# A change to a kernel

A Trainium2 kernel in Tile. Each change is traced through the code before it is run; then its result is given, and at the end why.

## The inputs

The reference program's inputs, by name, type and shape:

~~~text
x: float32 [64, 32, 256]
ctx_512: float32 [64, 257, 128]
L0_xattn_Wq: float32 [256, 1024]
L0_xattn_Wk: float32 [128, 1024]
L0_xattn_Wv: float32 [128, 1024]
L0_xattn_Wo: float32 [1024, 256]
L0_xattn_bo: float32 [256]
L0_attn_Wq: float32 [256, 256]
L0_attn_bq: float32 [256]
L0_attn_Wk: float32 [256, 256]
L0_attn_bk: float32 [256]
L0_attn_Wv: float32 [256, 256]
L0_attn_bv: float32 [256]
L0_attn_Wo: float32 [256, 256]
L0_attn_bo: float32 [256]
L0_attn_nrope_freq: float32 [1]
L0_ffn_Wr: float32 [8, 256]
L0_ffn_br: float32 [8]
L0_ffn_Wl1: float32 [8, 256, 1024]
L0_ffn_bl1: float32 [8, 1024]
L0_ffn_Wl2: float32 [8, 512, 256]
L0_ffn_bl2: float32 [8, 256]
L0_ffn_biases_N: float32 [8]
~~~

## The kernel

This version passes the check below.

~~~python
import math
from contextlib import ExitStack
import concourse.bass as bass
import concourse.tile as tile
from concourse import mybir
from concourse.masks import make_identity
from concourse._compat import with_exitstack
FP = mybir.dt.float32
U32 = mybir.dt.uint32
AF = mybir.ActivationFunctionType
ALU = mybir.AluOpType
AX = mybir.AxisListType
PSUM = bass.MemoryType.PSUM
P = 128
D = 256
TOK = 2048
NT = TOK // P
SEQ = 32
NB = 64
KVD = 128
M = 257
MC = 2
ML = MC * P
XH = 16
HD = 64
AH = 4
NE = 8
HID = 512
CAP = TOK
RW = D + NE + 1
NBK = (2 * TOK) // P + NE - 1
W1LEN = 2 * 2 * HID + 8
W2LEN = 5 * D
EARLY = 6
LATE = NBK - EARLY
LANES = 3
LIKELY = (34 - EARLY, 36 - EARLY)
EPS = 1e-5
BASE = 10000.0
MIN_L = 1.0 - 17 / 100.0
SDT_L = (BASE - MIN_L * BASE) * 2.0
FAR = 64
ANGLE = 2.0 * math.pi / (SEQ - 1)
QK_SCALE = HD**-0.5
@with_exitstack
def block_kernel(
    ctx: ExitStack,
    tc: tile.TileContext,
    x: bass.AP,
    ctx_t: bass.AP,
    ctx_a: bass.AP,
    ctx_last: bass.AP,
    xwq: bass.AP,
    xwk_t: bass.AP,
    xwv: bass.AP,
    xwo: bass.AP,
    xbo: bass.AP,
    awqkv: bass.AP,
    abqkv: bass.AP,
    awo: bass.AP,
    abo: bass.AP,
    freq: bass.AP,
    wr_t: bass.AP,
    br: bass.AP,
    bias_n: bass.AP,
    wall1: bass.AP,
    wall2: bass.AP,
    out: bass.AP,
):
    nc = tc.nc
    SP = mybir.EngineType.SP
    ctx.enter_context(tc.manual_schedule(engines={SP, mybir.EngineType.PE}))
    const = ctx.enter_context(tc.tile_pool(name="const", bufs=1))
    ps = ctx.enter_context(tc.tile_pool(name="ps", bufs=3, space=PSUM))
    ident = const.tile([P, P], FP, name="ident")
    make_identity(nc, ident)
    minus_half = const.tile([P, 1], FP, name="minus_half")
    nc.gpsimd.memset(minus_half, -0.5)
    zero = const.tile([P, 1], FP, name="zero")
    nc.gpsimd.memset(zero, 0.0)
    expert_id = const.tile([P, NE], FP, name="expert_id")
    nc.gpsimd.iota(
        expert_id, [[1, NE]], base=0, channel_multiplier=0, allow_small_or_imprecise_dtypes=True
    )
    def load(dst, src):
        nc.sync.dma_start(out=dst, in_=src)
    xs = {}
    xbo_bc = const.tile([P, D], FP, name="xbo_bc")
    xwq_sb = const.tile([P, 2, XH * HD], FP, name="xwq_sb")
    xwk_sb = const.tile([P, XH // 2, KVD], FP, name="xwk_sb")
    xwv_sb = const.tile([P, XH * HD], FP, name="xwv_sb")
    xwo_sb = const.tile([P, XH // 2, D], FP, name="xwo_sb")
    last_sb = const.tile([P, NB], FP, name="last_sb")
    def pool(name, bufs):
        return ctx.enter_context(tc.tile_pool(name=name, bufs=bufs))
    kvp = pool("kv", 2)
    xrp = pool("xr", 8)
    def load_tokens(t):
        xs[t] = xrp.tile([P, D], FP, tag="x", name=f"x{t}")
        load(xs[t], x[t * P : (t + 1) * P, :])
    def load_context(t):
        kv = kvp.tile([P, W1LEN], FP, tag="kv", name=f"kv{t}")
        kvT = kv[:, : 4 * M].rearrange("p (b m) -> p b m", b=4)
        kvA = kv[:, 4 * M : 4 * M + 4 * ML].rearrange("p (b c d) -> p b c d", b=4, c=MC)
        load(kvT, ctx_t[:, 4 * t : 4 * t + 4, :])
        load(kvA, ctx_a[:, 4 * t : 4 * t + 4, :, :])
        return kvT, kvA
    base = const.tile([P, 1], FP, name="base")
    for t in range(2):
        load_tokens(t)
    for i in range(4):
        w = slice(4 * HD * i, 4 * HD * (i + 1))
        load(xwq_sb[:, :, w], xwq[:, w].rearrange("(c p) k -> p c k", p=P))
        load(xwk_sb[:, 2 * i : 2 * i + 2, :], xwk_t[w, :].rearrange("(c p) k -> p c k", p=P))
    context0 = load_context(0)
    load(xwv_sb, xwv)
    load(last_sb, ctx_last)
    load(xwo_sb, xwo.rearrange("(c p) k -> p c k", p=P))
    for t in range(2, 4):
        load_tokens(t)
    load(xbo_bc, xbo.partition_broadcast(P))
    awqkv_sb = const.tile([P, 2, 3 * D], FP, name="awqkv_sb")
    awo_sb = const.tile([P, 2, D], FP, name="awo_sb")
    abqkv_bc = const.tile([P, 3 * D], FP, name="abqkv_bc")
    abo_bc = const.tile([P, D], FP, name="abo_bc")
    wr_sb = const.tile([P, 2, NE], FP, name="wr_sb")
    br_bc = const.tile([P, NE], FP, name="br_bc")
    bn_bc = const.tile([P, NE], FP, name="bn_bc")
    load(awqkv_sb, awqkv.rearrange("(c p) k -> p c k", p=P))
    load(abqkv_bc, abqkv.partition_broadcast(P))
    load(awo_sb, awo.rearrange("(c p) k -> p c k", p=P))
    load(abo_bc, abo.partition_broadcast(P))
    load(wr_sb, wr_t.rearrange("(c p) k -> p c k", p=P))
    load(br_bc, br.partition_broadcast(P))
    load(bn_bc, bias_n.partition_broadcast(P))
    cos = const.tile([P, 1, 16], FP, name="cos")
    sin = const.tile([P, 1, 16], FP, name="sin")
    routed = tc.dram_tile([NE * CAP, RW], FP, name="routed")
    qp = pool("q", 2)
    pp = pool("p", 2)
    ptp = pool("pt", 2)
    wk = pool("wk", 2)
    sm = pool("sm", 4)
    xp = pool("xp", 3)
    tb = pool("tb", 1)
    def bank(shape, name):
        return ps.tile([P] + shape, FP, tag="a", name=name)
    def normed(t, name, xn=None, pinned=False):
        st = sm.tile([P, 6], FP, tag="st", name=f"st{name}{t}")
        mv = sm.tile([P, 2], FP, tag="mv", name=f"mv{name}{t}")
        first = nc.vector.bn_stats(st, xs[t])
        if pinned:
            tc.keep_in_program_order(first)
        nc.vector.bn_aggr(mv, st)
        ve = sm.tile([P, 1], FP, tag="ve", name=f"ve{name}{t}")
        nc.vector.tensor_scalar(ve, mv[:, 1:2], EPS, None, ALU.add)
        rstd = sm.tile([P, 1], FP, tag="rstd", name=f"rstd{name}{t}")
        nc.gpsimd.tensor_tensor(rstd, ve, minus_half, ALU.pow)
        if xn is None:
            xn = wk.tile([P, D], FP, tag="xn", name=f"xn{name}{t}")
        nc.vector.tensor_scalar(xn, xs[t], mv[:, 0:1], rstd, ALU.subtract, ALU.mult)
        return xn
    def transposed(dst, src, n, name):
        pt = bank([n, P], f"tr{name}")
        for k in range(n):
            nc.tensor.transpose(pt[:, k, :], src[:, k * P : (k + 1) * P], ident)
        nc.scalar.copy(dst, pt)
    u_last = tc.dram_tile([4, NB * 4, D], FP, name="u_last")
    def last_rows():
        v_last = wk.tile([P, XH // 2, NB], FP, tag="v_last", bufs=1, name="v_last")
        pv = bank([XH // 2, NB], "pv")
        for m in range(XH // 2):
            nc.tensor.matmul(
                pv[:, m, :], xwv_sb[:, m * P : (m + 1) * P], last_sb, start=True, stop=True
            )
        nc.scalar.copy(v_last, pv)
        yield
        u_all = wk.tile([P, XH, 4, SEQ], FP, tag="cT", name="u_all")
        u_all = u_all.rearrange("p (a h) b n -> p a (h b n)", a=2)
        u_sb = [u_all[:, par, :].rearrange("p (m d) -> p m d", d=D) for par in range(2)]
        for half in range(2):
            pu = [bank([2, D], f"pu{half}_{par}") for par in range(2)]
            for i in range(2):
                for mm in range(2):
                    m = 4 * half + 2 * i + mm
                    for par in range(2):
                        r = par * HD
                        nc.tensor.matmul(
                            pu[par][mm * NB : (mm + 1) * NB, i, :],
                            v_last[r : r + HD, m, :],
                            xwo_sb[r : r + HD, m, :],
                            start=True,
                            stop=True,
                        )
            nc.vector.tensor_copy(u_sb[0][:, 2 * half : 2 * half + 2, :], pu[0])
            nc.scalar.copy(u_sb[1][:, 2 * half : 2 * half + 2, :], pu[1])
            yield
        for h4 in range(4):
            r = h4 // 2 * NB
            load(
                u_last[h4].rearrange("(s g) d -> s g d", g=4),
                u_sb[h4 % 2][r : r + NB, :, :],
            )
    def load_last(t):
        for h4 in range(4):
            load(
                u_ring[t % 3][h4 * 32 : h4 * 32 + 16, :],
                u_last[h4, 16 * t : 16 * t + 16, :],
            )
    queries = {}
    def cross_queries(c):
        xqT = wk.tile([P, 2, 2 * P], FP, tag="xqT", name=f"xqT{c}")
        xns = [normed(2 * c + j, "q", pinned=(c == 1)) for j in range(2)]
        yield
        for j in range(2):
            transposed(xqT[:, :, j * P : (j + 1) * P], xns[j], 2, f"q{2 * c + j}")
        qh = wk.tile([P, XH // 2, 2 * P], FP, tag="qh", bufs=1, name=f"qh{c}")
        q = qp.tile([P, 8, XH, SEQ], FP, tag="q", name=f"q{c}")
        queries[c] = q
        def of_heads(i):
            pq = [bank([2, 8, SEQ], f"pq{c}_{i}_{par}") for par in range(2)]
            for mm in range(2):
                m = 2 * i + mm
                for par in range(2):
                    r = par * HD
                    nc.tensor.matmul(
                        pq[par][:, mm, :, :].rearrange("p b n -> p (b n)"),
                        xwk_sb[r : r + HD, m, :],
                        qh[r : r + HD, m, :],
                        start=True,
                        stop=True,
                    )
            for par in range(2):
                dst = q[:, :, 4 * i + par : 4 * i + par + 3 : 2, :]
                dst = dst.rearrange("p b h n -> p h b n")
                if par:
                    nc.scalar.copy(dst, pq[par])
                else:
                    nc.vector.tensor_copy(dst, pq[par])
        for i in range(4):
            yield
            pq = bank([2, 2 * P], f"pqh{c}_{i}")
            for mm in range(2):
                m = 2 * i + mm
                for k in range(2):
                    nc.tensor.matmul(
                        pq[:, mm, :],
                        xwq_sb[:, k, m * P : (m + 1) * P],
                        xqT[:, k, :],
                        start=(k == 0),
                        stop=(k == 1),
                    )
            nc.scalar.mul(qh[:, 2 * i : 2 * i + 2, :], pq, QK_SCALE)
            if i:
                yield
                of_heads(i - 1)
        yield
        of_heads(3)
    def cross_probs(t, b, kvT):
        qb = queries[t // 2][:, 4 * (t % 2) + b, :, :].rearrange("p h n -> p (h n)")
        sums = sm.tile([P, 4], FP, tag="sums", name=f"sums{t}_{b}")
        inv = sm.tile([P, 4], FP, tag="inv", name=f"inv{t}_{b}")
        pr = pp.tile([P, 4, M], FP, tag="pr", name=f"pr{t}_{b}")
        probs[t, b] = pr
        for g in range(4):
            s = ps.tile([P, M], FP, tag="s", name=f"s{t}_{b}_{g}")
            nc.tensor.matmul(
                s, qb[:, g * P : (g + 1) * P], kvT[:, b, :], start=True, stop=True
            )
            nmx = sm.tile([P, 1], FP, tag="nmx", name=f"nmx{t}_{b}_{g}")
            nc.vector.tensor_reduce(nmx, s, AX.X, ALU.max, negate=True)
            nc.scalar.activation(
                pr[:, g, :], s, AF.Exp, bias=nmx, accum_out=sums[:, g : g + 1]
            )
            if g % 2:
                two = slice(g - 1, g + 1)
                nc.vector.reciprocal(inv[:, two], sums[:, two])
                for i in (g - 1, g):
                    nc.vector.tensor_scalar(
                        pr[:, i, :ML], pr[:, i, :ML], inv[:, i : i + 1], None, ALU.mult
                    )
            if g < 3:
                yield
        last = p_last[t % 2][b]
        nc.vector.tensor_tensor(last[:, 4 * b : 4 * b + 4], pr[:, :, ML], inv, ALU.mult)
    def probs_transposed(t, b, j, pr, pts):
        tp = ps.tile([P, 4 * P], FP, tag="t", bufs=2, name=f"tp{t}_{b}_{j}")
        for g in range(4):
            nc.tensor.transpose(
                tp[:, g * P : (g + 1) * P], pr[:, g, j * P : (j + 1) * P], ident
            )
        pt = ptp.tile([P, 4 * P], FP, tag=f"pt{j}", name=f"pt{t}_{b}_{j}")
        nc.scalar.copy(pt, tp)
        pts.append(pt)
    def cross_mix(t, b, pts, kvA, cT):
        pa = bank([4 * P], f"pa{t}_{b}")
        for j in range(MC):
            nc.tensor.matmul(
                pa, kvA[:, b, j, :], pts[j], start=(j == 0), stop=(j == MC - 1)
            )
        nc.scalar.copy(cT[:, :, b, :], pa.rearrange("p (h n) -> p h n", n=SEQ))
    def cross_output(t, cT, lastT, ut):
        xb = wk.tile([P, D], FP, tag="xb", name=f"xb{t}")
        nc.gpsimd.tensor_tensor(xb, xs[t], xbo_bc, ALU.add)
        ov = wk.tile([P, XH // 2, P], FP, tag="ov", bufs=1, name=f"ov{t}")
        for half in range(2):
            pv = bank([4, P], f"pov{t}_{half}")
            for i in range(4):
                m = 4 * half + i
                for par in range(2):
                    h = 2 * m + par
                    nc.tensor.matmul(
                        pv[par * HD : (par + 1) * HD, i, :],
                        xwv_sb[:, h * HD : (h + 1) * HD],
                        cT[:, h, :, :].rearrange("p b n -> p (b n)"),
                        start=True,
                        stop=True,
                    )
            if half:
                nc.scalar.copy(ov[:, 4:, :], pv)
            else:
                nc.vector.tensor_copy(ov[:, :4, :], pv)
        yield
        po = bank([D], f"po{t}")
        nc.tensor.matmul(
            po, lastT.rearrange("p b n -> p (b n)"), ut, start=True, stop=False
        )
        for m in range(XH // 2):
            nc.tensor.matmul(
                po, ov[:, m, :], xwo_sb[:, m, :], start=False, stop=(m == XH // 2 - 1)
            )
            if m == 3:
                yield
        nc.vector.tensor_tensor(xs[t], po, xb, ALU.add)
    def self_attention(t, xn):
        xaT = wk.tile([P, 2, P], FP, tag="xaT", name=f"xaT{t}")
        transposed(xaT, xn, 2, f"s{t}")
        yield
        qkv = wk.tile([P, 3 * D], FP, tag="qkv", name=f"qkv{t}")
        for lo, hi in ((0, 512), (512, 768)):
            pq = bank([hi - lo], f"pqkv{t}_{lo}")
            for k in range(2):
                nc.tensor.matmul(
                    pq, xaT[:, k, :], awqkv_sb[:, k, lo:hi], start=(k == 0), stop=(k == 1)
                )
            nc.vector.tensor_tensor(qkv[:, lo:hi], pq, abqkv_bc[:, lo:hi], ALU.add)
        yield
        heads = qkv[:, : 2 * D].rearrange("p (h d) -> p h d", d=HD)
        x1, x2 = heads[:, :, 32:48], heads[:, :, 48:64]
        cb, sb = cos.to_broadcast([P, 2 * AH, 16]), sin.to_broadcast([P, 2 * AH, 16])
        x1s = wk.tile([P, 2 * AH, 16], FP, tag="x1s", name=f"x1s{t}")
        x2s = wk.tile([P, 2 * AH, 16], FP, tag="x2s", name=f"x2s{t}")
        tc.keep_in_program_order(nc.vector.tensor_tensor(x1s, x1, sb, ALU.mult))
        nc.vector.tensor_tensor(x2s, x2, sb, ALU.mult)
        nc.vector.tensor_tensor(x1, x1, cb, ALU.mult)
        nc.vector.tensor_tensor(x2, x2, cb, ALU.mult)
        nc.vector.tensor_tensor(x1, x1, x2s, ALU.subtract)
        nc.vector.tensor_tensor(x2, x2, x1s, ALU.add)
        yield
        qkT = wk.tile([P, 4, P], FP, tag="qkT", name=f"qkT{t}")
        transposed(qkT, qkv, 4, f"qk{t}")
        yield
        sc = wk.tile([P, 2, 2, SEQ], FP, tag="sc", name=f"sc{t}")
        mx = sm.tile([P, 2, 2, 1], FP, tag="amx", name=f"amx{t}")
        for par in range(2):
            pss = bank([2, SEQ], f"pss{t}_{par}")
            r = par * HD
            for hh in range(2):
                for b in range(4):
                    nc.tensor.matmul(
                        pss[b * SEQ : (b + 1) * SEQ, hh, :],
                        qkT[r : r + HD, hh, b * SEQ : (b + 1) * SEQ],
                        qkT[r : r + HD, 2 + hh, b * SEQ : (b + 1) * SEQ],
                        start=True,
                        stop=True,
                    )
            nc.vector.tensor_reduce(mx[:, par, :, :], pss, AX.X, ALU.max)
            nc.vector.tensor_tensor(
                sc[:, par, :, :],
                pss,
                mx[:, par, :, :].to_broadcast([P, 2, SEQ]),
                ALU.subtract,
            )
        scf = sc.rearrange("p a h s -> p (a h) s")
        pr = wk.tile([P, AH, SEQ], FP, tag="apr", name=f"apr{t}")
        nc.scalar.activation(pr, scf, AF.Exp, bias=zero, scale=QK_SCALE)
        sums = sm.tile([P, AH, 1], FP, tag="asums", name=f"asums{t}")
        nc.vector.tensor_reduce(sums, pr, AX.X, ALU.add)
        inv = sm.tile([P, AH, 1], FP, tag="ainv", name=f"ainv{t}")
        nc.vector.reciprocal(inv, sums)
        nc.vector.tensor_tensor(pr, pr, inv.to_broadcast([P, AH, SEQ]), ALU.mult)
        dg = diag[t % 2]
        for b in range(4):
            r = slice(b * SEQ, (b + 1) * SEQ)
            nc.vector.transpose(dg[r, :, r], pr[r, :, :])
        yield
        pot = bank([2, P], f"pot{t}")
        for h in range(AH):
            par, hh = h % 2, h // 2
            nc.tensor.matmul(
                pot[par * HD : (par + 1) * HD, hh, :],
                qkv[:, 2 * D + h * HD : 2 * D + (h + 1) * HD],
                dg[:, par * 2 + hh, :],
                start=True,
                stop=True,
            )
        oT = wk.tile([P, 2, P], FP, tag="oT", name=f"oT{t}")
        nc.scalar.copy(oT, pot)
        yield
        xb = wk.tile([P, D], FP, tag="xb", name=f"axb{t}")
        nc.gpsimd.tensor_tensor(xb, xs[t], abo_bc, ALU.add)
        po = bank([D], f"apo{t}")
        for k in range(2):
            nc.tensor.matmul(po, oT[:, k, :], awo_sb[:, k, :], start=(k == 0), stop=(k == 1))
        nc.vector.tensor_tensor(xs[t], po, xb, ALU.add)
        queue = nc.sync if t < NT - 2 else nc.gpsimd
        queue.dma_start(out=out[t * P : (t + 1) * P, :], in_=xs[t])
    def route(t, xr):
        nc.gpsimd.tensor_copy(xr[:, RW - 1 : RW], token[:, t : t + 1])
        xT = wk.tile([P, 2, P], FP, tag="xrT", name=f"xrT{t}")
        transposed(xT, xr, 2, f"r{t}")
        yield
        pr = bank([NE], f"pr{t}")
        for k in range(2):
            nc.tensor.matmul(pr, xT[:, k, :], wr_sb[:, k, :], start=(k == 0), stop=(k == 1))
        sc = sm.tile([P, NE], FP, tag="rsc", name=f"rsc{t}")
        nc.vector.tensor_tensor(sc, pr, br_bc, ALU.add)
        sel = sm.tile([P, NE], FP, tag="rsel", name=f"rsel{t}")
        nc.vector.tensor_tensor(sel, sc, bn_bc, ALU.add)
        top = sm.tile([P, 8], FP, tag="rtop", name=f"rtop{t}")
        nc.vector.max(top, sel)
        idx = sm.tile([P, 8], U32, tag="ridx", name=f"ridx{t}")
        nc.vector.max_index(idx, top, sel)
        idf = sm.tile([P, 2, 1], FP, tag="ridf", name=f"ridf{t}")
        nc.vector.tensor_copy(idf[:, :, 0], idx[:, 0:2])
        two = sm.tile([P, 2, NE], FP, tag="rtwo", name=f"rtwo{t}")
        nc.vector.tensor_tensor(
            two, expert_id2, idf.to_broadcast([P, 2, NE]), ALU.is_equal
        )
        both = sm.tile([P, NE], FP, tag="rboth", name=f"rboth{t}")
        nc.vector.tensor_tensor(both, two[:, 0, :], two[:, 1, :], ALU.add)
        nmx = sm.tile([P, 1], FP, tag="rnmx", name=f"rnmx{t}")
        nc.vector.tensor_reduce(nmx, sc, AX.X, ALU.max, negate=True)
        ex = sm.tile([P, NE], FP, tag="rex", name=f"rex{t}")
        nc.scalar.activation(ex, sc, AF.Exp, bias=nmx)
        nc.vector.tensor_tensor(ex, ex, both, ALU.mult)
        tot = sm.tile([P, 1], FP, tag="rtot", name=f"rtot{t}")
        nc.vector.tensor_reduce(tot, ex, AX.X, ALU.add)
        inv = sm.tile([P, 1], FP, tag="rinv", name=f"rinv{t}")
        nc.vector.reciprocal(inv, tot)
        ew = xr[:, D : D + NE]
        nc.vector.tensor_scalar(ew, ex, inv, None, ALU.mult)
        yield
        pk = bank([NE], f"pk{t}")
        nc.tensor.matmul(pk, before, both, start=True, stop=False)
        nc.tensor.matmul(pk, ones, seen, start=False, stop=True)
        at = sm.tile([P, 1, NE], FP, tag="rat", name=f"rat{t}")
        nc.vector.tensor_tensor(at[:, 0, :], pk, region[:, 0, :], ALU.add)
        nc.vector.tensor_tensor(seen, seen, both, ALU.add)
        nc.vector.tensor_tensor(two, two, at.to_broadcast([P, 2, NE]), ALU.mult)
        slot = sm.tile([P, 2], FP, tag="rslot", name=f"rslot{t}")
        nc.vector.tensor_reduce(slot, two, AX.X, ALU.add)
        slots = sm.tile([P, 2], U32, tag="rslots", name=f"rslots{t}")
        nc.vector.tensor_copy(slots, slot)
        for k in range(2):
            nc.gpsimd.indirect_dma_start(
                out=routed[:, :],
                out_offset=bass.IndirectOffsetOnAxis(ap=slots[:, k : k + 1], axis=0),
                in_=xr,
                in_offset=None,
            )
    def rest(t, cT, lastT, ut):
        yield from cross_output(t, cT, lastT, ut)
        xn = normed(t, "s")
        yield
        yield from self_attention(t, xn)
        xr = wk.tile([P, RW], FP, tag="xr", name=f"xr{t}")
        normed(t, "r", xr[:, 0:D])
        yield
        yield from route(t, xr)
    def small(shape, name, dt=FP):
        return tb.tile([P] + shape, dt, name=name)
    def counted(name):
        pc = bank([NE], f"pc_{name}")
        nc.tensor.matmul(pc, ones, seen, start=True, stop=True)
        count = small([1, NE], f"count_{name}")
        nc.vector.tensor_copy(count[:, 0, :], pc)
        return count
    def in_blocks(count, more, name):
        rounded = small([NE], f"rounded_{name}", U32)
        nc.vector.tensor_scalar(rounded, count[:, 0, :], float(more), None, ALU.add)
        whole = small([NE], f"whole_{name}", U32)
        nc.vector.tensor_scalar(whole, rounded, 7, None, ALU.logical_shift_right)
        blocks = small([1, NE], f"blocks_{name}")
        nc.vector.tensor_copy(blocks[:, 0, :], whole)
        return blocks
    def up_to(blocks, name):
        by = tb.tile([P, NE, NE], FP, tag="up_to", name=f"up_to_by_{name}")
        nc.vector.tensor_tensor(by, upto, blocks.to_broadcast([P, NE, NE]), ALU.mult)
        last = small([1, NE], f"up_to_{name}")
        nc.vector.tensor_reduce(last[:, 0, :], by, AX.X, ALU.add)
        return last
    def over_blocks(op, a, b, name):
        n = max(a.shape[1], b.shape[1])
        by = tb.tile([P, n, NE], FP, tag="by", bufs=2, name=f"{name}_by")
        nc.vector.tensor_tensor(by, a, b, op)
        total = small([n, 1], name)
        nc.vector.tensor_reduce(total, by, AX.X, ALU.add)
        return by, total
    lanes = []
    def lane_of_queries(i):
        flat = qp.tile([P, 8, XH, SEQ], FP, tag="q", name=f"lane{i}")
        flat = flat.rearrange("p a h n -> p (a h n)")
        lanes.append((flat[:, :W1LEN], flat[:, W1LEN : W1LEN + W2LEN]))
    def number(meta, k, b, most):
        return nc.values_load(
            meta[0:1, k, b : b + 1],
            engines=[SP],
            min_val=0,
            max_val=most,
            skip_runtime_bounds_check_because="formed from counts that bound it",
        )
    class Blocks:
        def __init__(self, name, n, lane):
            self.name, self.n, self.lane = name, n, lane
            self.meta = small([3, n], f"meta_{name}", U32)
            self.mine = small([n, NE], f"mine_{name}")
            self.gate = small([n], f"gate_{name}")
            self.to = small([n], f"to_{name}", U32)
            self.valid = self.spare = None
            self.xgs, self.xTs, self.ps, self.gs, self.experts = {}, {}, {}, {}, {}
        def gathered(self, b):
            xg = xp.tile([P, RW], FP, tag="xg", bufs=5, name=f"xg_{self.name}{b}")
            at = number(self.meta, 0, b, NE * CAP - P)
            nc.sync.dma_start(out=xg, in_=routed[bass.ds(at, P), :])
            self.xgs[b] = xg
        def weights(self, b, layers, sure=False):
            if b not in self.experts:
                e = number(self.meta, 1, b, NE - 1)
                self.experts[b] = e, {} if sure else {"cond": number(self.meta, 2, b, 1) > 0}
            e, cond = self.experts[b]
            for i in layers:
                nc.sync.dma_start(
                    out=lanes[self.lane(b)][i], in_=(wall1, wall2)[i][bass.ds(e * P, P), :], **cond
                )
        def prepared(self, b):
            xg = self.xgs.pop(b)
            pt = bank([2, P], f"pxT_{self.name}{b}")
            for k in range(2):
                nc.tensor.transpose(pt[:, k, :], xg[:, k * P : (k + 1) * P], ident)
            xT = xp.tile([P, 2, P], FP, tag="bxT", bufs=2, name=f"bxT_{self.name}{b}")
            nc.scalar.copy(xT, pt)
            self.xTs[b] = xT
            gates = xp.tile([P, NE], FP, tag="gates", name=f"gates_{self.name}{b}")
            nc.vector.tensor_tensor(gates, xg[:, D : D + NE], self.mine[:, b, :], ALU.mult)
            one = slice(b, b + 1)
            nc.vector.tensor_reduce(self.gate[:, one], gates, AX.X, ALU.add)
            if self.valid is None:
                nc.vector.tensor_copy(self.to[:, one], xg[:, RW - 1 : RW])
            else:
                nc.vector.scalar_tensor_tensor(
                    self.to[:, one], xg[:, RW - 1 : RW], self.valid[:, one],
                    self.spare[:, one], ALU.mult, ALU.add,
                )
        def first_half(self, b):
            self.ps[b] = [
                ps.tile([P, 4, P], FP, tag="s", name=f"pa_{self.name}{b}"),
                ps.tile([P, 4, P], FP, tag="t", bufs=2, name=f"pb_{self.name}{b}"),
            ]
            self.of_half(b, 0)
        def of_half(self, b, half):
            w, _ = lanes[self.lane(b)]
            for j in range(4):
                for k in range(2):
                    lo = k * 2 * HID + (half * 4 + j) * P
                    nc.tensor.matmul(
                        self.ps[b][half][:, j, :], w[:, lo : lo + P], self.xTs[b][:, k, :],
                        start=(k == 0), stop=(k == 1),
                    )
        def second_half(self, b):
            self.of_half(b, 1)
            w, _ = lanes[self.lane(b)]
            pa, pb = self.ps.pop(b)
            del self.xTs[b]
            bias = 4 * HID
            sa = ptp.tile([P, 4 * P], FP, tag="pt0", name=f"sa_{self.name}{b}")
            g = ptp.tile([P, 4 * P], FP, tag="pt1", name=f"g_{self.name}{b}")
            for j in range(4):
                nc.scalar.activation(
                    sa[:, j * P : (j + 1) * P], pa[:, j, :], AF.Silu,
                    bias=w[:, bias + j : bias + j + 1],
                )
            for j in range(4):
                nc.vector.scalar_tensor_tensor(
                    g[:, j * P : (j + 1) * P], pb[:, j, :],
                    w[:, bias + 4 + j : bias + 5 + j], sa[:, j * P : (j + 1) * P],
                    ALU.add, ALU.mult,
                )
            self.gs[b] = g
        def combined(self, b):
            _, w = lanes[self.lane(b)]
            g = self.gs.pop(b)
            py = bank([D], f"py_{self.name}{b}")
            for j in range(4):
                nc.tensor.matmul(
                    py, g[:, j * P : (j + 1) * P], w[:, j * D : (j + 1) * D],
                    start=(j == 0), stop=(j == 3),
                )
            y = xp.tile([P, D], FP, tag="y", bufs=4, name=f"y_{self.name}{b}")
            nc.vector.tensor_tensor(y, py, w[:, 4 * D :], ALU.add)
            nc.vector.tensor_scalar(y, y, self.gate[:, b : b + 1], None, ALU.mult)
            nc.gpsimd.indirect_dma_start(
                out=out[:, :],
                out_offset=bass.IndirectOffsetOnAxis(ap=self.to[:, b : b + 1], axis=0),
                in_=y,
                in_offset=None,
                compute_op=ALU.add,
            )
    def early_blocks():
        bl = Blocks("early", EARLY, lambda b: b % 2)
        count = counted("early")
        full = in_blocks(count, 0, "early")
        last = up_to(full, "early")
        wide = [P, EARLY, NE]
        blk = early.rearrange("p a (l o) -> p (a l) o", o=1)
        past, eb = over_blocks(
            ALU.is_ge, blk.to_broadcast(wide), last.to_broadcast(wide), "eb_early"
        )
        _, begin = over_blocks(ALU.mult, past, full.to_broadcast(wide), "begin_early")
        nc.vector.tensor_tensor(bl.mine, early_expert, eb.to_broadcast(wide), ALU.is_equal)
        first = small([EARLY], "first_early")
        nc.vector.tensor_tensor(first, blk[:, :, 0], begin[:, :, 0], ALU.subtract)
        nc.vector.tensor_scalar(first, first, float(P), None, ALU.mult)
        ebf = eb[:, :, 0]
        nc.vector.scalar_tensor_tensor(
            bl.meta[:, 0, :], ebf, float(CAP), first, ALU.mult, ALU.add
        )
        nc.vector.tensor_copy(bl.meta[:, 1, :], ebf)
        nc.vector.tensor_tensor(bl.meta[:, 2, 2:], ebf[:, 2:], ebf[:, :-2], ALU.not_equal)
        done = small([1, NE], "done")
        nc.vector.tensor_tensor(done, full, last, ALU.subtract)
        nc.vector.tensor_scalar(done, done, float(EARLY), 0.0, ALU.add, ALU.max)
        nc.vector.tensor_tensor(done, done, full, ALU.min)
        return bl, done
    def late_blocks(done):
        bl = Blocks("late", LATE, lambda b: (b + 2) % LANES)
        count = counted("late")
        nb = in_blocks(count, P - 1, "late")
        nc.vector.tensor_tensor(nb, nb, done, ALU.subtract)
        nc.vector.tensor_scalar(nb[:, 0, 0:1], nb[:, 0, 0:1], 1.0, None, ALU.max)
        last = up_to(nb, "late")
        total = small([1], "total", U32)
        nc.vector.tensor_copy(total, last[:, 0, NE - 1 : NE])
        used = small([LATE // LANES, LANES], "used")
        nc.vector.tensor_scalar(
            used.rearrange("p i l -> p (i l)"), late, last[:, 0, NE - 1 : NE], None, ALU.is_lt
        )
        length = small([LANES], "length")
        nc.vector.tensor_reduce(length, used.rearrange("p i l -> p l i"), AX.X, ALU.add)
        blk = small([LATE // LANES, LANES], "blk")
        nc.vector.scalar_tensor_tensor(blk, used, -float(FAR), in_lane, ALU.mult, ALU.add)
        nc.vector.tensor_scalar(blk[:, :, 1], blk[:, :, 1], length[:, 0:1], None, ALU.add)
        nc.vector.tensor_scalar(
            blk[:, :, 2], blk[:, :, 2], length[:, 0:1], length[:, 1:2], ALU.add, ALU.add
        )
        blk = blk.rearrange("p i (l o) -> p (i l) o", o=1)
        wide = [P, LATE, NE]
        _, eb = over_blocks(
            ALU.is_ge, blk.to_broadcast(wide), last.to_broadcast(wide), "eb_late"
        )
        skew = small([1, NE], "skew")
        nc.vector.tensor_tensor(skew, nb, done, ALU.add)
        nc.vector.tensor_tensor(skew, skew, last, ALU.subtract)
        nc.vector.tensor_tensor(bl.mine, late_expert, eb.to_broadcast(wide), ALU.is_equal)
        _, skews = over_blocks(ALU.mult, bl.mine, skew.to_broadcast(wide), "skews")
        _, many = over_blocks(ALU.mult, bl.mine, count.to_broadcast(wide), "many")
        ebf, manyf = eb[:, :, 0], many[:, :, 0]
        first = small([LATE], "first")
        nc.vector.tensor_tensor(first, blk[:, :, 0], skews[:, :, 0], ALU.add)
        nc.vector.tensor_scalar(first, first, float(P), None, ALU.mult)
        start = small([LATE], "start")
        nc.vector.tensor_scalar(start, manyf, float(P), 0.0, ALU.subtract, ALU.max)
        nc.vector.tensor_tensor(start, start, first, ALU.min)
        expert = small([LATE], "expert")
        nc.vector.tensor_scalar(expert, ebf, float(NE - 1), None, ALU.min)
        nc.vector.scalar_tensor_tensor(
            bl.meta[:, 0, :], expert, float(CAP), start, ALU.mult, ALU.add
        )
        nc.vector.tensor_copy(bl.meta[:, 1, :], expert)
        other = small([LATE], "other")
        nc.vector.tensor_tensor(
            other[:, LANES:], ebf[:, LANES:], ebf[:, :-LANES], ALU.not_equal
        )
        nc.gpsimd.memset(other[:, :LANES], 1.0)
        nc.vector.scalar_tensor_tensor(
            bl.meta[:, 2, :], ebf, float(NE), other, ALU.is_lt, ALU.mult
        )
        place = small([LATE], "place")
        nc.vector.tensor_scalar(place, start, row, None, ALU.add)
        bl.valid = small([LATE], "valid")
        nc.vector.tensor_tensor(bl.valid, place, manyf, ALU.is_lt)
        nc.vector.tensor_tensor(first, place, first, ALU.is_ge)
        nc.vector.tensor_tensor(bl.valid, bl.valid, first, ALU.mult)
        bl.spare = small([LATE], "spare")
        nc.vector.tensor_scalar(
            bl.spare, bl.valid, 1.0, minus_spare, ALU.subtract, ALU.mult
        )
        return bl, total
    def rotary_tables():
        with tc.tile_pool(name="rope", bufs=1) as rp:
            pos = rp.tile([P, 1], FP, name="pos")
            for s in range(P // SEQ):
                nc.gpsimd.iota(
                    pos[s * SEQ : (s + 1) * SEQ, :],
                    [[0, 1]],
                    base=0,
                    channel_multiplier=1,
                    allow_small_or_imprecise_dtypes=True,
                )
            sig = rp.tile([P, 1], FP, name="sig")
            tc.keep_in_program_order(
                nc.scalar.activation(sig, base, AF.Exp, bias=zero, scale=-1.0)
            )
            tc.keep_in_program_order(nc.vector.tensor_scalar(sig, sig, 1.0, None, ALU.add))
            nc.vector.reciprocal(sig, sig)
            base2 = rp.tile([P, 1], FP, name="base2")
            nc.vector.tensor_scalar(base2, sig, SDT_L, MIN_L * BASE, ALU.mult, ALU.add)
            part = rp.tile([P, 1], FP, name="part")
            nc.gpsimd.memset(part, -1.0 / 16.0)
            root = [rp.tile([P, 1], FP, name=f"root{i}") for i in range(4)]
            nc.gpsimd.tensor_tensor(root[0], base2, part, ALU.pow)
            inv_freq = rp.tile([P, 16], FP, name="inv_freq")
            nc.vector.memset(inv_freq[:, 0:1], 1.0)
            for i in range(4):
                n = 1 << i
                nc.vector.tensor_scalar(
                    inv_freq[:, n : 2 * n], inv_freq[:, 0:n], root[i], None, ALU.mult
                )
                if i < 3:
                    nc.vector.tensor_tensor(root[i + 1], root[i], root[i], ALU.mult)
            def of_16(name):
                return rp.tile([P, 16], FP, name=name)
            t8, sq, s8, c8 = of_16("t8"), of_16("sq"), of_16("s8"), of_16("c8")
            nc.vector.tensor_scalar(t8, inv_freq, pos, ANGLE / 8, ALU.mult, ALU.mult)
            nc.vector.tensor_tensor(sq, t8, t8, ALU.mult)
            def series(acc, highest):
                nc.vector.tensor_scalar(acc, sq, term(highest), None, ALU.mult)
                for n in range(highest - 2, 1, -2):
                    nc.vector.scalar_tensor_tensor(acc, acc, term(n), sq, ALU.add, ALU.mult)
            def term(n):
                return (-1.0) ** (n // 2) / math.factorial(n)
            series(s8, 11)
            nc.vector.scalar_tensor_tensor(s8, s8, 1.0, t8, ALU.add, ALU.mult)
            series(c8, 10)
            nc.vector.tensor_scalar(c8, c8, 1.0, None, ALU.add)
            def doubled(s1, c1, s2, c2, name):
                nc.vector.scalar_tensor_tensor(s2, s1, 2.0, c1, ALU.mult, ALU.mult)
                square = of_16(name)
                nc.vector.tensor_tensor(square, s1, s1, ALU.mult)
                nc.vector.tensor_scalar(c2, square, -2.0, 1.0, ALU.mult, ALU.add)
            s4, c4, s2, c2 = of_16("s4"), of_16("c4"), of_16("s2"), of_16("c2")
            doubled(s8, c8, s4, c4, "square8")
            doubled(s4, c4, s2, c2, "square4")
            doubled(s2, c2, sin[:, 0, :], cos[:, 0, :], "square2")
    steps = (
        ("", "far", "ahead", "near", "far", ""),
        ("near", "far", "", "near", "far", ""),
        ("ahead", "far", "ahead", "near", "far", "ahead"),
        ("near", "", "ahead", "near", "", "far"),
        ("", "far", "ahead", "near", "far", ""),
        ("near", "far", "", "near", "far", ""),
        ("ahead", "far", "ahead", "near", "far", "ahead"),
        ("", "", "near", "near", "", "far"),
    )
    kvs, probs = {0: context0}, {}
    seqs = [(t, b) for t in range(NT) for b in range(4)]
    work = {"near": last_rows(), "far": iter(()), "ahead": cross_queries(0)}
    next(work["ahead"])
    diag = [const.tile([P, AH, P], FP, name=f"diag{i}") for i in range(2)]
    for d in diag:
        nc.vector.memset(d, 0.0)
    u_ring = [const.tile([P, D], FP, name=f"u{i}") for i in range(3)]
    p_last = [
        [const.tile([P, 32], FP, name=f"p_last{i}_{b}") for b in range(4)] for i in range(2)
    ]
    for u in u_ring:
        nc.vector.memset(u, 0.0)
    for ring in p_last:
        for p in ring:
            nc.vector.memset(p, 0.0)
    def iota(shape, pattern, base, by_partition, name):
        it = const.tile([P] + shape, FP, name=name)
        nc.gpsimd.iota(
            it,
            pattern,
            base=base,
            channel_multiplier=by_partition,
            allow_small_or_imprecise_dtypes=True,
        )
        return it
    ones = const.tile([P, P], FP, name="ones")
    nc.gpsimd.memset(ones, 1.0)
    before = iota([P], [[1, P]], 0, -1, "before")
    nc.vector.tensor_scalar(before, before, 0.0, None, ALU.is_gt)
    region = iota([1, NE], [[0, 1], [CAP, NE]], 0, 0, "region")
    expert_id2 = iota([2, NE], [[0, 2], [1, NE]], 0, 0, "expert_id2")
    upto = iota([NE, NE], [[1, NE], [-1, NE]], 0, 0, "upto")
    nc.vector.tensor_scalar(upto, upto, 0.0, None, ALU.is_ge)
    late = iota([LATE], [[1, LATE]], 0, 0, "late")
    in_lane = iota([LATE // LANES, LANES], [[1, LATE // LANES], [0, LANES]], FAR, 0, "in_lane")
    late_expert = iota([LATE, NE], [[0, LATE], [1, NE]], 0, 0, "late_expert")
    early = iota([EARLY // 2, 2], [[1, EARLY // 2], [EARLY // 2, 2]], 0, 0, "early")
    early_expert = iota([EARLY, NE], [[0, EARLY], [1, NE]], 0, 0, "early_expert")
    row = iota([1], [[0, 1]], 0, 1, "row")
    minus_spare = iota([1], [[0, 1]], -TOK, -1, "minus_spare")
    token = iota([NT], [[P, NT]], 0, 1, "token")
    seen = const.tile([P, NE], FP, name="seen")
    nc.gpsimd.memset(seen, 0.0)
    none = xp.tile([P, RW], FP, tag="xg", bufs=5, name="none")
    nc.gpsimd.memset(none, 0.0)
    for e in range(NE):
        load(routed[e * CAP : e * CAP + P, :], none)
    load(out[TOK : TOK + P, :], none[:, :D])
    warm = bank([P], "warm")
    for _ in range(10):
        nc.tensor.matmul(warm, ident, ident, start=True, stop=True)
    scores = cross_probs(0, 0, kvs[0][0])
    for i in range(5):
        next(work["ahead"])
    next(scores)
    for i in range(2):
        next(work["ahead"])
    next(scores)
    for _ in work["ahead"]:
        pass
    for _ in scores:
        pass
    for n, (t, b) in enumerate(seqs):
        if n == 1:
            work["ahead"] = cross_queries(1)
            next(work["ahead"])
        if n == 2:
            next(work["ahead"])
        if n == 3:
            load(base, freq.partition_broadcast(P))
        if n == 5:
            rotary_tables()
        if t == NT - 1 and b == 0:
            blocks, done = early_blocks()
            lane_of_queries(0)
        if b == 0:
            cT = wk.tile([P, XH, 4, SEQ], FP, tag="cT", name=f"cT{t}")
            lastT = wk.tile([P, 4, SEQ], FP, tag="lastT", name=f"lastT{t}")
            if t + 1 < NT:
                kvs[t + 1] = load_context(t + 1)
            if t % 2 == 0 and t + 4 < NT:
                for j in (t + 4, t + 5):
                    load_tokens(j)
        place = iter(steps[4 * (t % 2) + b])
        def step():
            name = next(place)
            if name:
                next(work[name], None)
        scores = iter(())
        if n + 1 < len(seqs):
            t1, b1 = seqs[n + 1]
            scores = cross_probs(t1, b1, kvs[t1][0])
        pr, pts = probs.pop((t, b)), []
        probs_transposed(t, b, 0, pr, pts)
        step()
        next(scores, None)
        next(scores, None)
        step()
        probs_transposed(t, b, 1, pr, pts)
        nc.vector.transpose(lastT[:, b, :], p_last[t % 2][b])
        next(scores, None)
        step()
        next(scores, None)
        step()
        step()
        cross_mix(t, b, pts, kvs[t][1], cT)
        step()
        if t == NT - 1 and b == 1:
            load_last(t)
            blocks.weights(0, (0, 1), sure=True)
            for i in range(EARLY - 1):
                blocks.gathered(i)
        if b == 3:
            if t < NT - 1:
                load_last(t)
            if t % 2:
                for _ in work["ahead"]:
                    pass
                if t + 3 < NT:
                    work["ahead"] = cross_queries((t + 3) // 2)
                    next(work["ahead"])
            for _ in work["far"]:
                pass
            work["far"] = work["near"]
            work["near"] = rest(t, cT, lastT, u_ring[t % 3])
    lane_of_queries(1)
    lane2 = wk.tile([P, XH, 4, SEQ], FP, tag="cT", name="lane2b")
    lane2 = lane2.rearrange("p h b n -> p (h b n)")
    lanes.append((kvp.tile([P, W1LEN], FP, tag="kv", name="lane2a"), lane2[:, :W2LEN]))
    load(lanes[2][0], wall1[:P, :])
    load(lanes[2][1], wall2[:P, :])
    blocks.weights(1, (0, 1), sure=True)
    def do(units):
        for unit in units.split():
            if unit in work:
                next(work[unit], None)
            else:
                b = int(unit[1:])
                {
                    "x": blocks.prepared,
                    "a": blocks.first_half,
                    "b": blocks.second_half,
                    "c": blocks.combined,
                }[unit[0]](b)
                if unit[0] == "c" and b + 2 < EARLY:
                    blocks.weights(b + 2, (0, 1))
    do("near far x0")
    blocks.gathered(EARLY - 1)
    do("far near near a0 far x1 b0 near far near near c0 near a1 near far b1 x2 far a2 near c1")
    do("far near x3 b2 a3 near c2 near x4 b3 near a4")
    late, total = late_blocks(done)
    do("c3")
    for b in range(3):
        late.gathered(b)
    do("b4 x5 a5 c4")
    late.weights(1, (0, 1))
    do("b5")
    late.prepared(0)
    early_ones, blocks = blocks, late
    def run(lo, hi, before=None):
        for b in range(lo, hi):
            if b + 3 < hi:
                blocks.gathered(b + 3)
            if b + 1 < hi:
                blocks.prepared(b + 1)
            blocks.first_half(b)
            if b > lo:
                blocks.combined(b - 1)
                if b - 1 + LANES < hi:
                    blocks.weights(b - 1 + LANES, (1,))
            elif before:
                before()
            blocks.second_half(b)
            if b + LANES < hi:
                blocks.weights(b + LANES, (0,))
            if b == 4:
                yield
        blocks.combined(hi - 1)
    def and_run(lo, hi):
        for b in range(lo, min(lo + 3, hi)):
            blocks.gathered(b)
            blocks.weights(b, (0, 1))
        blocks.prepared(lo)
        for _ in run(lo, hi):
            pass
    def last_early():
        early_ones.combined(EARLY - 1)
        late.weights(2, (0, 1))
    main = run(0, LIKELY[0], last_early)
    next(main)
    used = nc.values_load(
        total[0:1, :],
        min_val=0,
        max_val=LATE,
        skip_runtime_bounds_check_because="formed from counts that bound it",
    )
    for _ in main:
        pass
    with tc.If(used > LIKELY[0]):
        and_run(LIKELY[0], LIKELY[1])
        with tc.If(used > LIKELY[1]):
            and_run(LIKELY[1], LATE)
def kernel(**inputs):
    import numpy as np
    import concourse.bacc as bacc
    from concourse.bass_utils import run_bass_kernel_spmd
    a = {k: np.asarray(v) for k, v in inputs.items()}
    ctx512 = a["ctx_512"]
    def by_row(name, n):
        w = a[f"L0_ffn_{name}"].reshape(NE, n, P, -1)
        return w.transpose(0, 2, 1, 3).reshape(NE * P, -1)
    laid = {
        "x": a["x"].reshape(TOK, D),
        "ctx_t": ctx512.transpose(2, 0, 1),
        "ctx_a": ctx512[:, :ML].reshape(NB, MC, P, KVD).transpose(2, 0, 1, 3),
        "ctx_last": ctx512[:, ML].T,
        "xwq": a["L0_xattn_Wq"],
        "xwk_t": a["L0_xattn_Wk"].T,
        "xwv": a["L0_xattn_Wv"],
        "xwo": a["L0_xattn_Wo"],
        "xbo": a["L0_xattn_bo"],
        "awqkv": np.concatenate([a[f"L0_attn_W{n}"] for n in "qkv"], axis=1),
        "abqkv": np.concatenate([a[f"L0_attn_b{n}"] for n in "qkv"]),
        "awo": a["L0_attn_Wo"],
        "abo": a["L0_attn_bo"],
        "freq": a["L0_attn_nrope_freq"],
        "wr_t": a["L0_ffn_Wr"].T,
        "br": a["L0_ffn_br"],
        "bias_n": a["L0_ffn_biases_N"],
        "wall1": np.concatenate([by_row("Wl1", 2), by_row("bl1", 8)], axis=1),
        "wall2": np.concatenate(
            [by_row("Wl2", 4), np.repeat(a["L0_ffn_bl2"], P, axis=0)], axis=1
        ),
    }
    nc = bacc.Bacc("TRN2", target_bir_lowering=False, num_devices=1)
    arrays, args = {}, []
    for name, v in laid.items():
        v = np.ascontiguousarray(v)
        arrays[f"in_{name}"] = v
        args.append(
            nc.dram_tensor(
                f"in_{name}", v.shape, mybir.dt.from_np(v.dtype), kind="ExternalInput"
            ).ap()
        )
    args.append(nc.dram_tensor("out_x", (TOK + P, D), FP, kind="ExternalOutput").ap())
    with tile.TileContext(nc) as tc:
        block_kernel(tc, *args)
    r = run_bass_kernel_spmd(nc, [arrays], core_ids=[0])
    return r.results[0]["out_x"][:TOK].reshape(NB, SEQ, D)
~~~

## The check

Each version is built for the chip and then run in the instruction-level simulator with its race detector on. The run must end, and the outputs must be finite and agree with the reference within bounds. A version can fail by a data race, a semaphore race, a deadlock, NaN or inf, wrong values, a read of memory that it has not written, or a refusal by the build. The simulator fills memory that was never written with NaN and refuses most reads of bytes that still belong to an earlier tile. Tile gives a tile its slot at its first write; tiles of one tag take their slots in the order in which the code first writes them, while other ready work may be reordered; a deadlock over slots is found when the kernel is built.

## Change 1, to the kernel above

~~~diff
--- before.py
+++ after.py
@@ -60,6 +60,7 @@
     awo: bass.AP,
     abo: bass.AP,
     freq: bass.AP,
+    wr: bass.AP,
     wr_t: bass.AP,
     br: bass.AP,
     bias_n: bass.AP,
@@ -143,6 +144,11 @@
     sm = pool("sm", 4)
     xp = pool("xp", 3)
     tb = pool("tb", 1)
+    wr_rows = []
+    for e in range(NE):
+        tag, bufs = (("y", 4), ("bxT", 2), ("gates_wr", 2))[(e > 3) + (e > 5)]
+        wr_rows.append(xp.tile([P, D], FP, tag=tag, bufs=bufs, name=f"wr_row{e}"))
+        load(wr_rows[e], wr[e, :].partition_broadcast(P))
     def bank(shape, name):
         return ps.tile([P] + shape, FP, tag="a", name=name)
     def normed(t, name, xn=None, pinned=False):
@@ -417,14 +423,27 @@
         queue.dma_start(out=out[t * P : (t + 1) * P, :], in_=xs[t])
     def route(t, xr):
         nc.gpsimd.tensor_copy(xr[:, RW - 1 : RW], token[:, t : t + 1])
-        xT = wk.tile([P, 2, P], FP, tag="xrT", name=f"xrT{t}")
-        transposed(xT, xr, 2, f"r{t}")
-        yield
-        pr = bank([NE], f"pr{t}")
-        for k in range(2):
-            nc.tensor.matmul(pr, xT[:, k, :], wr_sb[:, k, :], start=(k == 0), stop=(k == 1))
         sc = sm.tile([P, NE], FP, tag="rsc", name=f"rsc{t}")
-        nc.vector.tensor_tensor(sc, pr, br_bc, ALU.add)
+        if t < NT - 3:
+            sums = sm.tile([P, NE], FP, tag="rsums", name=f"rsums{t}")
+            for half in range(2):
+                for e in range(NE // 2 * half, NE // 2 * (half + 1)):
+                    prod = xp.tile([P, D], FP, tag="xg", bufs=5, name=f"rprod{t}_{e}")
+                    nc.gpsimd.tensor_tensor(prod, xr[:, 0:D], wr_rows[e], ALU.mult)
+                    nc.vector.tensor_reduce(sums[:, e : e + 1], prod, AX.X, ALU.add)
+                if half == 0:
+                    yield
+            nc.vector.tensor_tensor(sc, sums, br_bc, ALU.add)
+        else:
+            xT = wk.tile([P, 2, P], FP, tag="xaT", name=f"xrT{t}")
+            transposed(xT, xr, 2, f"r{t}")
+            yield
+            pr = bank([NE], f"pr{t}")
+            for k in range(2):
+                nc.tensor.matmul(
+                    pr, xT[:, k, :], wr_sb[:, k, :], start=(k == 0), stop=(k == 1)
+                )
+            nc.vector.tensor_tensor(sc, pr, br_bc, ALU.add)
         sel = sm.tile([P, NE], FP, tag="rsel", name=f"rsel{t}")
         nc.vector.tensor_tensor(sel, sc, bn_bc, ALU.add)
         top = sm.tile([P, 8], FP, tag="rtop", name=f"rtop{t}")
@@ -999,6 +1018,7 @@
         "awo": a["L0_attn_Wo"],
         "abo": a["L0_attn_bo"],
         "freq": a["L0_attn_nrope_freq"],
+        "wr": a["L0_ffn_Wr"],
         "wr_t": a["L0_ffn_Wr"].T,
         "br": a["L0_ffn_br"],
         "bias_n": a["L0_ffn_biases_N"],
~~~

### Trace

1. The diff by hunk.
   - Hunk 1: new argument `wr` between `freq` and `wr_t`.
   - Hunk 2: eight tiles `wr_row0..7` in pool `xp`, tags `y` (4), `bxT` (2), `gates_wr` (2), each written by a broadcast DMA on SP.
   - Hunk 3: for `t < NT - 3`, `route` drops its PE transposes and matmuls. It uses GpSimd products into tag `xg` (5) and VectorE reductions into `rsums`. For t = 13, 14, 15 the PE path stays, with its transposed tile moved from tag `xrT` to `xaT`. The `sc` tile() call moves up.
   - Hunk 4: `laid` gains `"wr"`.

2. Do arguments still meet their arrays? `args` follows the order of `laid`. There `"wr"` stands after `"freq"` and before `"wr_t"`, the place it has in the signature. The load of `wr_t` as `"(c p) k -> p c k"` into [128, 2, 8] makes `wr_t` 256 by 8, so `L0_ffn_Wr` is 8 by 256. `wr[e, :]` has 256 elements, and its broadcast is [128, 256], the shape of `wr_row{e}`. The binding is right.

3. Which tag does each row take? `(e > 3) + (e > 5)` gives 0 for e = 0..3, 1 for e = 4 and 5, 2 for e = 6 and 7. That is four tiles in four `y` slots, two in two `bxT` slots and two in two `gates_wr` slots. No load waits for a slot, so the SP queue, which is held in program order, does not stop for one here. The later `y` and `bxT` tiles also have 256 fp32 per partition and the same `bufs`.

4. Can a later `y` or `bxT` tile be wanted before the rows are finished with? The rows are read only by `route(t)` for t at most 12. `rest(12)` becomes `near` after t = 12, b = 3, becomes `far` after t = 13, b = 3, and is drained by `for _ in work["far"]` at t = 14, b = 3. The first later `bxT` is written by `prepared(0)` in `do("near far x0")`, and the first `y` by `combined(0)`; both come after the loop. Their first writes therefore follow every row read in the code, and Tile's release makes them wait for those reads. No cycle arises, and no row is overwritten before t = 12 has used it.

5. The `xg` tag has a first user `none`, read by eight loads to `routed` and one to `out` before the loop. After it come products: 13 tokens tiles times 8, or 104. Could a product occupy a slot that `gathered` needs on SP? `gathered(0..4)` is called at t = 15, b = 1, after the last product, which belongs to t = 12 and is drained in t = 14. Each product has a single reader, the `tensor_reduce` written directly after it. For t = 0, products e = 0..3 take four slots, and e = 4 takes one that `none` or an earlier product has freed. Program order alone can serve all of these, so slots close without a loop of waits. Shape [P, 256] fits the slot sized for 265 elements.

6. Does the product read written data? `normed(t, "r", xr[:, 0:D])` writes columns 0..255 of `xr` and is followed by a `yield` before `route`. The product reads exactly `xr[:, 0:D]`. `rsums` is fully written: half 0 writes columns 0..3, half 1 writes 4..7, before `tensor_tensor(sc, sums, br_bc, ALU.add)`. The GpSimd product reads rows loaded by DMA; Tile records that dependency and emits the wait. GpSimd's neighbours are the `token` copy into column 264, which is disjoint, and the scatter, which reads `xr` after `ew`.

7. Operand legality. GpSimd reads and writes SBUF only; the Trainium skill's GPSIMD page bars PSUM, which is not touched here. VectorE reduces along the free axis into a [P, 1] fp32 slice, which its per-partition lanes allow. All dtypes are fp32, so no low-precision accumulation appears. VectorE's `sums` and `br_bc` are both full-height SBUF tiles starting in quadrant 0.

8. Are yields preserved? The old `route` yielded after the transposes and after `ew`. The new branch yields after half 0, or after the transposes, and again after `ew`. The count is two on both branches, so `steps` and the `do(...)` strings reach the same points, and `seen` advances at the same places before `counted("early")` and `counted("late")`.

9. The tag `xaT`, two slots: can `xrT13` and a neighbour lock? In t = 14, `far` is `rest(13)` and `near` is `rest(14)`. `xaT14` is written in one near step and read in the next. `xrT13` is written in one far step and read in the next far step. The following tile of the tag in the near stream, `xrT14`, is written many steps later, in t = 15 as `far`, by which time `rest(13)` has been drained. `xaT15` and `xrT14` meet in t = 15 and just after; again each stream holds at most one unread tile, and `xrT15` comes after the whole attention of t = 15. PE order therefore never puts a needed read behind a write that waits for it.

10. Space, since the tile total is large. Bytes per partition before: `const` 50368, `kv` 16448, `xr` 8192, `q` 32768, `p` 8224, `pt` 8192, `wk` 62592, `sm` 3200, `xp` 11680, `tb` 6976, the rope pool 1024. The sum is 209664, against about 208 KiB (212992) usable as the Trainium skill's SBUF page gives it. The change adds 2 × 1024 for `gates_wr` and 4 × 32 for `rsums`, and removes 2 × 1024 for `xrT`. The new total is 209792, so it fits.

11. Values: does the expert choice move? The reduction forms the same 256-term dot product in fp32, in another order. A shift of about a millionth could change a choice only at a near tie; otherwise `sel`, `two` and the gates agree. The hand tail for t = 13..15 keeps `wr_sb`, which is still loaded.

12. PSUM: t below 13 takes two fewer `a` tiles, `tr` and `pr`. The removed PE work carried no wait that other code depended on, because `pk` depends on `both` and `seen` through Tile's tracking. No bank gains an access.

13. Weighing: no fault was reached. The riskiest new access is the reuse of `y`, `bxT` and `xg` slots across routing and experts. It closes on `for _ in work["far"]: pass` at t = 14, before `blocks.gathered(i)` at t = 15. A near tie in routing is the remaining small risk. The forecast is a pass.

Verdict before the run: it passes the check (chance of passing: 88 in 100).

### Result

The version passed the check.

## Why change 1 passed

A near version deadlocked:

~~~text
DeadlockException: Deadlock detected!
Tile rprod13_0_7137 (needed by I-7138, InstTensorTensor from kernel.py::432) is waiting for a slot of tag 'xg' of pool 'xp' (bufs=5); all of that tag's slots are held by xg_early0_7086, xg_early1_7091, xg_early2_7096, xg_early3_7101, xg_early4_7106.
If the tiles on a line above must be live at the same time, raise bufs= for their tag or give some of them another tag.
  line 1041, in kernel: with tile.TileContext(nc) as tc:
~~~

From that version to this one:

~~~diff
--- before.py
+++ after.py
@@ -425,5 +425,5 @@
         nc.gpsimd.tensor_copy(xr[:, RW - 1 : RW], token[:, t : t + 1])
         sc = sm.tile([P, NE], FP, tag="rsc", name=f"rsc{t}")
-        if t < NT - 2:
+        if t < NT - 3:
             sums = sm.tile([P, NE], FP, tag="rsums", name=f"rsums{t}")
             for half in range(2):
~~~

The place most easily broken is tag `xg`, whose five slots serve both the routing products and the gathered blocks. `if t < NT - 3:` keeps products to t at most 12.

`rest` has 13 segments. The `steps` rows give six to `near` and seven to `far`, so `rest(12)` ends as `far` during t = 14. `blocks.gathered(i)` fills five `xg` slots at t = 15, b = 1, after every product has been reduced.

With `NT - 2`, `rest(13)` is `far` in t = 15. Its four steps in b = 0 and b = 1 reach segment 10; the products begin in segment 11, at b = 2, after the gathers. The message names exactly this: `rprod13_0` waits while `xg_early0` to `xg_early4` hold all of the tag's slots.

Those slots are freed only by `prepared`, whose transposes follow `pk13` on PE, an engine held in code order by `manual_schedule`. `pk13` needs `both`, hence the products, which closes the cycle. The message prints only the slot wait; the PE half comes from the code. The deciding rule is that a tag's tiles take slots in the order of their first writes, as the check states.

On a chip. No chip run of this version is shown, and a pass in the simulator leaves that open.

The trace in hindsight. The forecast was right. Step 5 decided it: 13 × 8 = 104 products, the last before the five gathers.

Step 9 is false: "In t = 14, `far` is `rest(13)` and `near` is `rest(14)`". They are `rest(12)` and `rest(13)`; `rest(14)` is created after t = 14, b = 3. It also puts `xrT14` "in t = 15 as `far`"; `rest(14)` becomes `far` only after t = 15. Its "`xaT15` and `xrT14` meet in t = 15 and just after" is false too: both are written after the loop, in the `do(...)` strings, and `xaT15` is read before `xrT14` is written. The two `xaT` slots still suffice.

Step 10's `p` 8224 omits padding: 4112 pads to 4128, so 8256, and the new total is 209824, which still fits.

The pass settles the doubts over space, slots and near ties in routing for the check's inputs.

To carry over. When a pool tag is lent to a second use, count generator steps to find which iteration last writes it, and compare that with the first write of the tiles that hold all its slots until later in-order PE work.
